# A change to a kernel

A Trainium2 kernel in raw Bass. Each change is traced through the code before it is run; then its result is given, and at the end why.

## The inputs

From the reference program:

~~~python
kernel_name = 'mk_gnn_preln_d2_gnn_r32_a3cde5'
~~~

The reference program's inputs, by name, type and shape:

~~~text
x: float32 [3125, 128]
src: int32 [100000]
dst: int32 [100000]
edge_weight: float32 [100000]
L0_gnn_ln1_g: float32 [128]
L0_gnn_ln1_b: float32 [128]
L0_gnn_W_head: float32 [128, 128]
L0_gnn_W_tail: float32 [128, 128]
L0_gnn_W_ent: float32 [128, 128]
L0_gnn_attn: float32 [1, 8, 16]
L0_gnn_ln2_g: float32 [128]
L0_gnn_ln2_b: float32 [128]
L0_gnn_W_ff1: float32 [512, 128]
L0_gnn_b_ff1: float32 [512]
L0_gnn_W_ff2: float32 [128, 512]
L0_gnn_b_ff2: float32 [128]
L1_gnn_W0: float32 [128, 128]
L1_gnn_b0: float32 [128]
L1_gnn_W1: float32 [128, 128]
L1_gnn_b1: float32 [128]
L1_gnn_W2: float32 [128, 128]
L1_gnn_b2: float32 [128]
~~~

## The kernel

This version passes the check below. Parts that the changes do not touch are left out, as marked.

~~~python
from contextlib import ExitStack
import concourse.bass as bass
from concourse import mybir
F32 = mybir.dt.float32
BF16 = mybir.dt.bfloat16
I32 = mybir.dt.int32
ALU = mybir.AluOpType
ACT = mybir.ActivationFunctionType
AX = mybir.AxisListType
P = 128
N_NODES = 3125
N_EDGES = 100000
F = 128
BN = 125
NB = N_NODES // BN
HEADS, HD = 8, 16
D_FF = 4 * F
FFC = D_FF // P
HOPS, ALPHA, SLOPE, EPS = 5, 0.15, 0.2, 1e-5
LAYERS = 3
TILES = -(-N_EDGES // P)
CHUNKS = 16
ITEM_COUNT = N_EDGES // P + NB
G = 4
SLOTS = 4
PER_ITER = G * SLOTS
ITEMS = -(-ITEM_COUNT // PER_ITER) * PER_ITER
ITERS = ITEMS // PER_ITER
GROUPS = ITERS * SLOTS
CI = ITEMS // CHUNKS
L = CI * P
GB = -(-GROUPS // P)
KB = -(-ITEMS // P)
BANK = 512
# ... lines 35 to 40 stand in the diff
AHEAD = SLOTS - 1
TABLES = HOPS - 1
WN = 5
WINDOWS = N_NODES // WN
# ... lines 45 to 56 left out
RING = 5
# ... lines 58 to 63 left out
ROUND = 1.5 * 2.0 ** 23
# ... lines 65 to 76 left out
def bank_buckets(k):
    return k * BPB, min(NB, (k + 1) * BPB)
PARTS = ((0, (BANKS + 1) // 2), ((BANKS + 1) // 2, BANKS))
def part_buckets(part):
    return part[0] * BPB, min(NB, part[1] * BPB)
def gnn_stack(nc, a, out):
    ctx = ExitStack()
    with ctx:
        def sb(name, shape, dt=F32):
            return ctx.enter_context(nc.sbuf_tensor(name, shape, dt))
        def sem(name):
# ... lines 88 to 96 stand in the diff
        packed = [dram(f"packed{k}", (TILES * P, 4)) for k in range(SORT_PASSES)]
        item_bucket_d = dram("item_bucket_d", (KB * P,), I32)
        item_key_d = dram("item_key_d", (CHUNKS, KB * P // CHUNKS, P))
        adj = dram("adj", (P, WINDOWS + WIN_SPARE, ROW))
        win_d = dram("win_d", (WIN_ITEMS,))
        cols_d = dram("cols_d", (P, 3 * WIN_ITEMS))
        dinv_d = dram("dinv_d", (N_NODES,))
# ... lines 104 to 107 left out
        h0 = sb("h0", [P, NB, F])
# ... lines 109 to 112 left out
        ex_it = sb("ex_it", [P, ITEMS, HEADS])
# ... lines 114 to 122 left out
        w_raw = raw[:, 0:3 * F].rearrange("p (k f) -> p k f", f=F)
        w_qkv = sb("w_qkv", [P, 3 * F])
        ff1_raw = raw[:, 3 * F:3 * F + D_FF].rearrange("p (c f) -> p c f", f=F)
        ff1_t = sb("ff1_t", [P, D_FF])
        ff2_raw = raw[:, 3 * F + D_FF:3 * F + 2 * D_FF]
        ff2_t = sb("ff2_t", [P, FFC, F])
        w_gcn = sb("w_gcn", [P, LAYERS, F])
        b_ff1 = sb("b_ff1", [P, FFC])
        rowvec = sb("rowvec", [P, 6, F])
        G1, B1, G2, B2, BFF2, ATTN = range(6)
        b_gcn = sb("b_gcn", [P, LAYERS])
# ... lines 134 to 157 left out
        U = sb("U", [P, 3 * L])
# ... lines 159 to 161 left out
        KEY_MAIN = L - P
        key = U[:, 0:KEY_MAIN]
        key_last = sb("key_last", [P, P])
        at = [0]
# ... lines 166 to 170 left out
        x_sb, na, nb_pad = node
        nb_ = nb_pad[:, 0:NB]
# ... lines 173 to 176 left out
        ga_wide = ga_flat.rearrange("p (s g f) -> p s g f", s=SLOTS, g=G)
# ... lines 178 to 183 left out
        dloc_b = hT[:, BN * G // 2:BN * G // 2 + KB * P // 2].bitcast(BF16)
        item_deg = ex_it[:].rearrange("p i h -> p (i h)")[:, 0:GB * BN * G].rearrange("p (k n g) -> p k n g", k=GB, g=G)
        dst_all = ga_flat[:, 0:TILES].bitcast(I32)
        dst_next = hT[:, TILES:2 * TILES].bitcast(I32)
        dst_allf = hT[:, 0:TILES]
        dst_allw = hT[:, 2 * TILES:3 * TILES]
        row_all = U[:, 0:3 * KB * P].bitcast(I32).rearrange("p (k n) -> p k n", k=KB)
# ... lines 191 to 196 stand in the diff
            n = shape[0] if len(shape) == 1 else shape[0] * shape[1]
            sort_at[0] += n
            assert sort_at[0] <= 2 * NB * F
            v = U[:, sort_at[0] - n:sort_at[0]]
            return v if len(shape) == 1 else v.rearrange("p (t c) -> p t c", c=shape[1])
        edges = sort_part(TILES, 4)
        s_raw = sort_part(TILES)
        s_digit = sort_part(TILES)
# ... lines 205 to 250 left out
        win_out = sem("win_out")
# ... lines 252 to 271 left out
        consts_in = sem("consts_in")
        dst_in = sem("dst_in")
        x_in = sem("x_in")
        masks_set = sem("masks_set")
# ... lines 276 to 280 left out
        rows_ready = sem("rows_ready")
# ... lines 282 to 286 left out
        key_out = sem("key_out")
        key_in = sem("key_in")
# ... lines 289 to 303 left out
        edges_copied = sem("edges_copied")
# ... lines 305 to 319 left out
        got_first = [sem(f"got_first{k}") for k in range(SLOTS)]
# ... lines 321 to 326 stand in the diff
        gcn_done = sem("gcn_done")
        msgs_ready = sem("msgs_ready")
        groups_done = sem("groups_done")
        step_link = sem("step_link")
# ... lines 331 to 339 left out
        table_out = sem("table_out")
# ... lines 341 to 357 left out
        x_again = sem("x_again")
# ... lines 359 to 373 left out
        def cut(*at):
            return list(zip(at[:-1], at[1:]))
        def msgs_before(s):
            return GROUPS + 1 + 2 * s * GROUPS
        def item_of(r, k, ahead=0):
            return r * PER_ITER + (k + ahead) * G
# ... lines 380 to 383 left out
        WIN_COUNT_AT, WIN_GATHER_AT, WIN_ROWS_AT, WIN_TURN_AT, WIN_OUT_AT = 8, 14, 22, 26, 31
        KEY_LOAD_AT, KEY_AT, KEY_AT2 = 33, 38, 40
        KEY_PER_ITER = CHUNKS // 4
        WHY_BOUNDED = "a count of the NB bounds at or below the item"
        WHY_WINDOWS = "a window or a spare row after them"
        def buckets_of(pe, i):
            _, b = nc.values_load_multi_w_load_instructions(bucket_row[0:1, bass.ds(i, G)], engines=(pe.engine,),
# ... lines 391 to 396 left out
        def turned_rows(v):
# ... lines 398 to 403 stand in the diff
        def _(sp):
            in_rows = {n: a[n][0:TILES * P].rearrange("(p t) -> p t", p=P) for n in FIELDS}
            sp.dma_start(dst_all, in_rows["dst"]).then_inc(dst_in, 16)
# ... lines 407 to 429 stand in the diff
                for n in range(SORT_PASSES):
                    sp.wait_ge(sort_moved, 16 * TILES * (n + 1))
                    sp.dma_start(edges, packed[n].rearrange("(p t) c -> p t c", p=P)).then_inc(sort_in, 16)
                sp.wait_ge(sort_split, 1)
# ... lines 434 to 459 stand in the diff
                                 allow_slow_non_contiguous=True).then_inc(win_out, 16)
                    sp.wait_ge(win_cols, 4)
# ... lines 462 to 477 stand in the diff
                        sp.dma_start(edge_fe[:, bass.ds(item_of(r, k), G), :],
                                     ga_wide[:, k, :, F:2 * F]).then_inc(stored[k], 16)
            sp.wait_ge(shares_ready, EXP_PARTS)
            for k in range(SLOTS):
                sp.wait_ge(stored[k], 16 * (ITERS + (k == SLOTS - 1)))
            with sp.Fori(0, ITERS) as r:
                for k in range(SLOTS):
                    sp.wait_ge(groups_done, r * SLOTS + (k + 1))
                    sp.dma_start(ga[:, k], edge_fe[:, bass.ds(item_of(r, k), G), :]).then_inc(loaded[k], 16)
# ... lines 487 to 489 left out
            for n in range(HOPS):
                if n:
                    with sp.Fori(0, BUILD_ITERS) as r:
                        for u in range(BSLOTS):
                            _, to = nc.values_load_multi_w_load_instructions(
                                target[0:1, bass.ds(win_item(n, r, u), BG)], engines=(sp.engine,), min_val=0,
                                max_val=WINDOWS + WIN_SPARE - 1, skip_runtime_bounds_check_because=WHY_WINDOWS)
                            sp.wait_ge(acc_ready, r * BSLOTS + (steps_before(n) + u + 2))
                            for j in range(BG):
# ... lines 499 to 508 stand in the diff
            sp.dma_start(dinv_d.rearrange("(b p) -> p b", p=BN), dinv[0:BN],
                         allow_slow_non_contiguous=True).then_inc(dinv_out, 16)
            buckets_d = adj[:, 0:WINDOWS, :].rearrange("p (q w) c -> p q (w c)", q=NB)
            def load_bucket(u, q):
                sp.dma_start(ring[u], buckets_d[:, bass.ds(q, 1), :].rearrange("p q c -> p (q c)")
                             ).then_inc(adj_in[u], 16)
            sp.wait_ge(hops_done, 1)
            for u in range(RING):
                if u == 3:
                    sp.wait_ge(dinv_out, 16)
                    sp.dma_start(dinv_row, dinv_d.partition_broadcast(P)).then_inc(dinv_in, 16)
                    sp.wait_ge(x_used, 1)
                if u == 4:
                    sp.wait_ge(ff2_done, BANKS)
                load_bucket(u, u)
            for n in range(LAYERS):
# ... lines 525 to 529 left out
                for r0, r1, ahead in passes:
                    with sp.Fori(r0, r1) as r:
# ... lines 532 to 534 left out
            for k in range(BANKS):
                b0, b1 = bank_buckets(k)
# ... lines 537 to 543 stand in the diff
            pool.wait_ge(masks_set, 1)
            pool.affine_select(out=ident[:], in_=ident[:], compare_op=ALU.not_equal, fill=1.0, base=0,
# ... lines 546 to 548 left out
            pool.iota(item_t[:], pattern=[[P, KB]], base=0, channel_multiplier=1).then_inc(masks_set, 1)
# ... lines 550 to 555 left out
            pool.iota(grp_i[:, 0, :].rearrange("p (k g) -> p k g", g=G), pattern=[[G * P, GB], [1, G]],
                      base=G * (P - 1), channel_multiplier=-G).then_inc(masks_set, 1)
# ... lines 558 to 563 stand in the diff
                          allow_small_or_imprecise_dtypes=True).then_inc(sort_masks, 1)
                pool.memset(s_lower, 1.0).then_inc(sort_masks, 1)
# ... lines 566 to 568 left out
                for n in range(SORT_PASSES):
                    with pool.Fori(0, TILES) as r:
                        pool.wait_ge(sort_ranked, r + (n * TILES + 1))
# ... lines 572 to 574 left out
                pool.wait_ge(sort_moved, 16 * TILES * SORT_PASSES)
# ... lines 576 to 578 left out
            for k in range(KB):
                pool.indirect_dma_start(row_all[:, k, :], None, tiles,
                                        bass.IndirectOffsetOnAxis(ap=item_t[:, k:k + 1], axis=0)).then_inc(rows_in, 16)
            def gather_pass(before, table, to, r0=0, r1=ITERS):
                with pool.Fori(r0, r1) as r:
                    for k in range(SLOTS):
                        pool.wait_ge(staged, r * SLOTS + (before + k + 1))
                        pool.sem_inc(begun, 1)
                        for j in range(G - (k == SLOTS - 1 and r0 >= FULL_ITERS)):
                            landed = got if table is tab_he else (got_first, got_second, got, got)[j]
                            pool.indirect_dma_start(
                                to[:, k, j, :], None, table,
                                bass.IndirectOffsetOnAxis(ap=stage[:, k, j:j + 1], axis=0)).then_inc(landed[k], 16)
            pool.wait_ge(table_out, 2 * 16)
            gather_pass(0, tab_he, ga_wide, 0, WIN_GATHER_AT)
            pool.wait_ge(win_known, 1)
            for k in range(KW):
                pool.indirect_dma_start(win_all[:, k, :].bitcast(I32), None, tiles,
                                        bass.IndirectOffsetOnAxis(ap=win_t[:, k:k + 1], axis=0)).then_inc(win_rows_in, 16)
# ... lines 598 to 618 left out
            chain(g.tensor_copy(wrow[0:1, WIN_ITEMS - 1:], wtmp[:, WIN_ITEMS - 1:]))
            chain(g.tensor_tensor(wtmp, wtmp, wrow[0:1], ALU.subtract))
# ... lines 621 to 627 stand in the diff
        def _(act):
            def std(n, part=(0, BANKS)):
                c0, c1 = part_buckets(part)
                act.wait_ge(var_ready, n)
                nc.scalar.activation(stat[0:BN, 2, c0:c1], stat[0:BN, 1, c0:c1], ACT.Sqrt).then_inc(std_ready, 1)
            def turn_out(n, part):
                for k in range(*part):
                    b0, b1 = bank_buckets(k)
                    act.wait_ge(turned, n * BANKS + k + 1)
                    nc.scalar.copy(hT[:, b0 * BN:b1 * BN], bank(k, (b1 - b0) * BN)).then_inc(turned_out, 1)
            def stage_group(r, k, ahead=0):
                to = (k + ahead) % SLOTS
                nc.scalar.copy(stage[:, to, :], src_it[:, bass.ds(item_of(r, k, ahead), G)]).then_inc(staged, 1)
            def stage_pass(s):
                with act.Fori(0, ITERS) as r:
# ... lines 643 to 648 stand in the diff
                turn_out(0, part_)
                if n == 0:
                    for v, to in enumerate((dloc, w_it)):
                        act.wait_ge(rows_turned, v + 1)
                        nc.scalar.copy(to[:], turned_rows(v)).then_inc(items_ready, 1)
            for q, (b0, b1) in enumerate(PROJ):
                act.wait_ge(proj_done, q + 1)
                for col, to in ((0, na), (2, x_sb)):
                    nc.scalar.copy(to[0:BN, b0:b1, :], proj_view(q, col)).then_inc(proj_out, 1)
# ... lines 658 to 665 left out
            def score_groups(r0, r1):
                with act.Fori(r0, r1) as r:
                    for k in range(SLOTS):
                        act.wait_ge(hot_turned, r * SLOTS + (k + 1))
                        nc.scalar.copy(hot_t[:, k % 2], bank(k % 2)[0:BN].rearrange("p (g e) -> p g e", g=G)
                                       ).then_inc(hot_t_out, 1)
                        act.wait_ge(scores_done, r * SLOTS + (SLOTS + k))
                        act.wait_ge(stored[(k + AHEAD) % SLOTS], r * 16 + 16)
                        stage_group(r, k, AHEAD)
            score_groups(0, WIN_TURN_AT)
            for n in range(4):
# ... lines 677 to 683 stand in the diff
                j0, j1 = n * BPB, min(CI, (n + 1) * BPB)
                act.wait_ge(score_turned, n + 1)
                nc.scalar.copy(e_sc[:, j0 * P:j1 * P], bank(n % BANKS, (j1 - j0) * P)).then_inc(score_out, 1)
            for n in range(EXP_PARTS):
                act.wait_ge(shifted, n + 1)
                w = L // EXP_PARTS
# ... lines 690 to 695 left out
            for n in range(EXP_PARTS):
                act.wait_ge(shifted, EXP_PARTS + n + 1)
# ... lines 698 to 708 stand in the diff
                    nc.scalar.activation(dinv[0:BN], dinv[0:BN], ACT.Sqrt).then_inc(std_ready, 1)
            std(5, PARTS[0])
            turn_out(1, PARTS[0])
            std(6, PARTS[1])
            for part_ in PARTS:
                if part_[0]:
                    turn_out(1, part_)
                for q in range(*part_):
                    b0, b1 = bank_buckets(q)
# ... lines 718 to 720 left out
                    for c in range(FFC):
                        act.wait_ge(ff1_done, q * FFC + c + 1)
                        nc.scalar.activation(ffa[:, c, 0:n], bank(c, n), ACT.Relu,
                                             bias=b_ff1[:, c:c + 1]).then_inc(ff1_out, 1)
# ... lines 725 to 727 left out
            for n in range(LAYERS):
                with act.Fori(0, NB // RING) as r:
                    for u in range(RING):
                        act.wait_ge(conv_scaled, r * RING + (n * NB + u + 1))
                        nc.scalar.activation(turned_q[:, u, :], turned_q[:, u, :],
                                             ACT.Relu if n < LAYERS - 1 else ACT.Identity,
                                             bias=b_gcn[:, n:n + 1]).then_inc(conv_out, 1)
        @block.tensor
        def _(pe):
# ... lines 737 to 763 left out
            def turn(n, rows_, part):
                pe.wait_ge(h_ready, len(PARTS) * n + PARTS.index(part) + 1)
                for k in range(*part):
                    b0, b1 = bank_buckets(k)
# ... lines 768 to 778 left out
            with pe.If(pe.value_load(disorder[0:1, 0:1], min_val=0, max_val=TILES * P) != 0):
                pe.wait_ge(sort_masks, 3)
                for n in range(SORT_PASSES):
                    pe.wait_ge(sort_counted, n + 1)
                    nc.tensor.matmul(bank(0, RADIX), ones[:], s_count, start=True, stop=True).then_inc(sort_summed, 1)
                    with pe.Fori(0, TILES) as r:
                        pe.wait_ge(sort_hot, r + (n * TILES + 1))
                        nc.tensor.matmul(bank(1, RADIX), s_lower, s_hot, start=True, stop=True)
                        nc.tensor.matmul(bank(2, RADIX), ones[:], s_hot, start=True, stop=True).then_inc(sort_prefix, 1)
                pe.wait_ge(sort_ranked, TILES * SORT_PASSES)
            pe.wait_ge(consts_in, 16 * LOADS)
            for k in range(3):
                nc.tensor.transpose(bank(0)[:, k * F:(k + 1) * F], w_raw[:, k, :], ident[:])
            for c in range(FFC):
                nc.tensor.transpose(bank(1)[:, c * P:(c + 1) * P], ff1_raw[:, c, :], ident[:])
            for c in range(FFC):
                t = nc.tensor.transpose(bank(2)[:, c * F:(c + 1) * F], ff2_raw[:, c * P:(c + 1) * P], ident[:])
# ... lines 796 to 804 stand in the diff
                t.then_inc(rows_turned, 1)
            pe.wait_ge(items_ready, 2)
            turn(0, na, PARTS[1])
            pe.wait_ge(turned_out, BANKS)
            pe.wait_ge(src_ready, 1)
            for q, (b0, b1) in enumerate(PROJ):
# ... lines 811 to 819 left out
            pe.wait_ge(slide_set, 1)
# ... lines 821 to 837 left out
            def score_groups(r0, r1):
                with pe.Fori(r0, r1) as r:
                    for k in range(SLOTS):
                        pe.wait_ge(msgs_ready, r * SLOTS + (k + 1))
                        for j in range(G):
                            t = nc.tensor.transpose(bank(k % 2)[0:BN, j * P:(j + 1) * P], hot[:, k, j, :], ident[:])
                        t.then_inc(hot_turned, 1)
                        buckets = buckets_of(pe, item_of(r, k))
                        pe.wait_ge(hot_t_out, r * SLOTS + (k + 1))
                        pe.wait_ge(scores_done, r * SLOTS + (SLOTS + k - 1))
                        for j, b in enumerate(buckets):
                            mm = nc.tensor.matmul(bank(2 + k % 2)[:, j * F:(j + 1) * F], hot_t[:, k % 2, j, :],
                                                  nb_pad[0:BN, bass.ds(b, 1), :].rearrange("p b f -> p (b f)"),
                                                  start=True, stop=True)
                        mm.then_inc(tails_ready, 1)
# ... lines 853 to 868 left out
            pe.wait_ge(scores_done, SLOTS + GROUPS)
            by_chunk = ex_it[:].rearrange("p (j c) h -> p j (c h)", c=CHUNKS)
            for n in range(-(-CI // BPB)):
                if n >= BANKS:
                    pe.wait_ge(score_out, n - BANKS + 1)
# ... lines 874 to 885 left out
            for n in range(-(-CI // BPB)):
# ... lines 887 to 889 left out
                if n >= BANKS:
                    pe.wait_ge(exp_out, n - BANKS + 1)
# ... lines 892 to 896 left out
            for n in range(HOPS):
                if n:
                    pe.wait_ge(sums_out, n * BANKS)
                clear(range(BANKS))
                sum_pass(n)
            for part_ in PARTS:
# ... lines 903 to 905 left out
                pe.wait_ge(turned_out, BANKS + part_[1])
                for q in range(*part_):
                    b0, b1 = bank_buckets(q)
# ... lines 909 to 925 left out
            for k in range(BANKS):
                pe.wait_ge(turned_out, 2 * BANKS + k + 1)
                b0, b1 = bank_buckets(k)
# ... lines 929 to 932 left out
            pe.wait_ge(table_ready, 1 + BANKS)
# ... lines 934 to 956 left out
        def _(dve):
            count = [0]
            def link(ins):
                count[0] += 1
                ins.then_inc(dve_link, 1)
                dve.wait_ge(dve_link, count[0])
# ... lines 963 to 965 left out
            def layernorm(to, x, scratch, n, part=(0, BANKS)):
                c0, c1 = part_buckets(part)
                to, x, scratch = (y[0:BN, c0:c1] for y in (to, x, scratch))
# ... lines 969 to 1029 left out
            def message_groups(s, r0, r1):
                with dve.Fori(r0, r1) as r:
                    for k in range(SLOTS):
                        dve.wait_ge(got_first[k], led_at(s, r))
                        dve.wait_ge(got_second[k], led_at(s, r))
                        dve.wait_ge(got[k], got_at(s, r, k, r0))
# ... lines 1036 to 1046 left out
            def sort_edges():
# ... lines 1048 to 1058 left out
                for n in range(SORT_PASSES):
# ... lines 1060 to 1071 left out
                    steps, before = [0], sort_count[0]
                    STEPS = 8 + 4 * (n == 0)
                    with dve.Fori(0, TILES) as r:
                        def step(ins):
                            steps[0] += 1
                            ins.then_inc(sort_link, 1)
                            dve.wait_ge(sort_link, r * STEPS + (before + steps[0]))
# ... lines 1079 to 1081 left out
                        dve.wait_ge(sort_prefix, r + (n * TILES + 1))
# ... lines 1083 to 1101 left out
                        dve.wait_ge(sort_moved, r * 16 + 16 * (n * TILES + 1))
# ... lines 1103 to 1109 left out
            dve.sem_inc(scores_done, SLOTS)
# ... lines 1111 to 1145 left out
            v.tensor_scalar(item_t[:], item_f[:, 2, :], float(TILES - 1), None, ALU.min).then_inc(tiles_known, 1)
# ... lines 1147 to 1149 left out
            link(v.scalar_tensor_tensor(out=grp_f[:, 0, :], in0=grp_f[:, 1, :], scalar=float(CI),
# ... lines 1151 to 1154 left out
            link(v.tensor_reduce(grp_f[:, 1, :], grp_hot[:], AX.X, ALU.add))
            tt(grp_hot[:], grp_f[:, 1, :].unsqueeze(2).to_broadcast(by_group),
               thr[:, 0, 0:NB].unsqueeze(1).to_broadcast(by_group), ALU.is_equal)
            dve.wait_ge(weights_turned, 1)
# ... lines 1159 to 1165 stand in the diff
            for n, part_ in enumerate(PARTS):
                c0, c1 = part_buckets(part_)
                layernorm(na, h0, nb_, 2 + n, part_)
                tt(na[0:BN, c0:c1], na[0:BN, c0:c1], over_nodes(G1, c1 - c0), ALU.mult)
                v.tensor_tensor(na[0:BN, c0:c1], na[0:BN, c0:c1], over_nodes(B1, c1 - c0), ALU.add).then_inc(h_ready, 1)
                if n == 0:
# ... lines 1172 to 1180 stand in the diff
            for q, (b0, b1) in enumerate(PROJ):
                dve.wait_ge(proj_out, 2 * (q + 1))
                v.tensor_copy(nb_[0:BN, b0:b1, :], proj_view(q, 1)).then_inc(tails_out, 1)
                v.tensor_scalar(fe_a[0:BN, b0:b1, :], proj_view(q, 2), ALPHA, None,
# ... lines 1185 to 1187 left out
            dve.wait_ge(key_out, 16 * (P // CHUNKS))
# ... lines 1189 to 1191 left out
            with dve.Fori(0, ITERS) as r:
                for k in range(SLOTS):
                    dve.wait_ge(hots_used, r * SLOTS + (k + 1))
                    v.tensor_tensor(hot_b[:, k], dloc_b[:, bass.ds(item_of(r, k), G)].unsqueeze(1).to_broadcast([P, BN, G]),
# ... lines 1196 to 1200 left out
            link(v.tensor_scalar(log_deg[0:BN], log_deg[0:BN], 1.0 / HD, None, ALU.mult))
            v.tensor_tensor(nb_[0:BN, 0:NB], nb_[0:BN, 0:NB], over_f(log_deg[0:BN]), ALU.mult).then_inc(scaled, 1)
# ... lines 1203 to 1208 stand in the diff
                        onehots(hot, r, k, 1).then_inc(msgs_ready, 1)
                        heads = ga_wide[:, k, :, 0:F]
                        dve.wait_ge(got[k], got_at(0, r, k, r0))
# ... lines 1212 to 1228 stand in the diff
            run_deg, before_deg = stat[0:BN, 0, :], stat[0:BN, 1, :]
            link(v.tensor_tensor_scan(run_deg, ones[0:BN, 0:NB], deg_n[0:BN], 0.0, ALU.mult, ALU.add))
# ... lines 1231 to 1250 left out
            v.tensor_scalar(win_t[:], win_it[:], float(TILES - 1), None, ALU.min).then_inc(win_known, 1)
# ... lines 1252 to 1265 left out
            dve.wait_ge(key_in, 16 * 2 * CHUNKS)
            link(v.memset(gap[:], 0.0))
            tt(gap[:, 1:half], key[:, 1:half], key[:, 0:half - 1], ALU.not_equal)
            score_groups(KEY_AT, KEY_AT2)
            tt(gap[:, half:KEY_MAIN], key[:, half:], key[:, half - 1:KEY_MAIN - 1], ALU.not_equal)
            tt(gap[:, KEY_MAIN:KEY_MAIN + 1], key_last[:, 0:1], key[:, KEY_MAIN - 1:], ALU.not_equal)
            tt(gap[:, KEY_MAIN + 1:L], key_last[:, 1:], key_last[:, :-1], ALU.not_equal)
            link(v.tensor_scalar(gap[:], gap[:], -BIG, None, ALU.mult))
            score_groups(KEY_AT2, FULL_ITERS)
            link(v.tensor_reduce(ends[:, 1:2], gap[:, 0:L], AX.X, ALU.min))
# ... lines 1276 to 1281 stand in the diff
            dve.sem_inc(key_free, 1)
            dve.wait_ge(score_out, -(-CI // BPB))
            def scan_carried(n, to, gaps, data, last, back, summing=False):
                none = 0.0 if summing else -BIG
                ops = (ALU.mult, ALU.add) if summing else (ALU.add, ALU.max)
                link(v.tensor_tensor_scan(to, gaps, data, none, *ops))
                v.tensor_copy(ends[:, 0:1], last).then_inc(ends_ready, 1)
                dve.wait_ge(ends_turned, n + 1)
                link(v.tensor_copy(rows[:], small[0:1, 0:4 * P].rearrange("o (k c h) -> o k h c", k=4, h=HEADS)))
# ... lines 1291 to 1293 left out
                gates, new, run, cut = (carry[0:1, k, :].rearrange("o (h c) -> o h c", h=HEADS) for k in range(4))
# ... lines 1295 to 1304 left out
                if summing:
                    link(v.tensor_scalar(cut, cut, -1.0, 1.0, ALU.mult, ALU.add))
                    v.tensor_tensor(to_col, cut, run, ALU.mult).then_inc(carry_ready, 1)
# ... lines 1308 to 1328 left out
            for n in range(-(-CI // BPB)):
                j0, j1 = n * BPB, min(CI, (n + 1) * BPB)
                dve.wait_ge(exp_turned, n + 1)
                v.tensor_copy(ex_it[:, j0 * CHUNKS:j1 * CHUNKS, :].rearrange("p i h -> p (i h)"),
                              bank(n % BANKS, (j1 - j0) * P)).then_inc(exp_out, 1)
            dve.wait_ge(exp_out, -(-CI // BPB))
            dve.sem_inc(acc_ready, 1)
            for n in range(HOPS):
# ... lines 1337 to 1348 left out
                for k in range(BANKS):
                    b0, b1 = bank_buckets(k)
                    v.tensor_tensor(na[0:BN, b0:b1], bank(k, (b1 - b0) * F)[0:BN].rearrange("p (b f) -> p b f", f=F),
                                    fe_a[0:BN, b0:b1], ALU.add).then_inc(sums_out, 1)
                dve.wait_ge(sums_out, (n + 1) * BANKS)
# ... lines 1354 to 1356 left out
                if n == HOPS - 2:
                    dve.wait_ge(std_ready, 4)
                    link(v.reciprocal(dinv[0:BN], dinv[0:BN]))
# ... lines 1360 to 1366 stand in the diff
                tt(nb_[0:BN, c0:c1], nb_[0:BN, c0:c1], over_nodes(G2, c1 - c0), ALU.mult)
                v.tensor_tensor(nb_[0:BN, c0:c1], nb_[0:BN, c0:c1], over_nodes(B2, c1 - c0), ALU.add).then_inc(h_ready, 1)
            tt(h0[0:BN], na[0:BN], x_sb[0:BN], ALU.add)
            tt(h0[0:BN], h0[0:BN], over_nodes(BFF2), ALU.add)
            dve.sem_inc(x_used, 1)
            for q in range(BANKS):
                b0, b1 = bank_buckets(q)
                dve.wait_ge(ff2_done, q + 1)
                v.tensor_tensor(h0[0:BN, b0:b1, :], h0[0:BN, b0:b1, :],
                                bank(4 + q % 2, (b1 - b0) * F)[0:BN].rearrange("p (b f) -> p b f", f=F),
                                ALU.add).then_inc(ff2_out, 1)
            dve.wait_ge(ff2_out, BANKS)
            for n, part_ in enumerate(PARTS):
                c0, c1 = part_buckets(part_)
                layernorm(na, h0, nb_, 7 + n, part_)
                v.tensor_scalar(na[0:BN, c0:c1], na[0:BN, c0:c1], 0.0, None, ALU.max).then_inc(h_ready, 1)
            for k in range(BANKS):
                b0, b1 = bank_buckets(k)
# ... lines 1385 to 1390 left out
            def add_loops(n, r, u):
                dve.wait_ge(adj_in[u % RING], r * 16 + 16 * (n * (NB // RING) + u // RING + 1))
                own = cells_of(u % RING)[:, :, bass.ds(r * RING + u, 1), :].rearrange("p w b d -> p w (b d)")
# ... lines 1394 to 1399 left out
            def next_rows(n, r, u):
                dve.wait_ge(next_done, r * RING + (n * NB + u + 1))
                to = (na, nb_)[n % 2][0:BN, bass.ds(r * RING + u, 1), :].rearrange("p b f -> p (b f)")
# ... lines 1403 to 1437 left out
~~~

## The check

Each version is built for the chip and then run in the instruction-level simulator with its race detector on. The run must end, and the outputs must be finite and agree with the reference within bounds. A version can fail by a data race, a semaphore race, a deadlock, NaN or inf, wrong values, a read of memory that it has not written, or a refusal by the build. The simulator fills memory that was never written with NaN and refuses most reads of bytes that still belong to an earlier tile. The race detector takes semaphore waits and drains, with what follows from them, as order. Queue order serves between TensorE's matmuls and transposes, except in the row-tile case below; on another engine it does not order a compute instruction's write after an earlier compute instruction's read, whatever the distance. It also counts as data races, when nothing orders them, two engines on one PSUM bank and 32-partition quadrant, reads included; two matmuls from different row tiles of one tiling mode into one bank and quadrant; and two Pool instructions in which different Q7 cores both read or both write the same 16 partitions, the cores being counted from each operand's start partition. A wait on an engine's compute instruction covers its earlier compute instructions. Most reads of SBUF or PSUM bytes last written under another tensor's name are refused, padding included.

## Change 1, to the kernel above

~~~diff
--- before.py
+++ after.py
@@ -35,6 +35,8 @@
 BPB = BANK // F
 BANKS = -(-NB // BPB)
 BIG = 1e30
+EVEN = BN // 16 * 16
+EVEN_TILES = TILES // 16 * 16
 PAD_ITEMS = ITEMS - ITEM_COUNT
 FULL_ITERS = ITERS - PAD_ITEMS
 assert PAD_ITEMS < CI and CI == ITERS
@@ -88,9 +90,9 @@
             return ctx.enter_context(nc.semaphore(name))
         def dram(name, shape, dt=F32):
             return nc.dram_tensor(name, shape, dt, kind="Internal").ap()
-        tab_he = dram("tab_he", (N_NODES, 2 * F))
+        tab_he = dram("tab_he", (P * NB, 2 * F))
         edge_fe = dram("edge_fe", (P, ITEMS, F))
-        tab_f = dram("tab_f", (N_NODES, F))
+        tab_f = dram("tab_f", (P * NB, F))
         FIELDS = ("src", "dst", "edge_weight")
         srt = dram("sorted", (TILES, len(FIELDS), P), I32)
         plain = [dram("sorted_" + n, (TILES, P), I32) for n in FIELDS]
@@ -191,6 +193,7 @@
         row_i = [row_all[:, :, n * P:(n + 1) * P] for n in range(2)]
         row_w = U[:, 0:3 * KB * P].rearrange("p (k n) -> p k n", k=KB)[:, :, 2 * P:3 * P]
         row_f = [ga_flat[:, TILES + k * KB * P:TILES + (k + 1) * KB * P].rearrange("p (k e) -> p k e", e=P) for k in range(3)]
+        row_b = nb_.rearrange("p b f -> p (b f)")[:, 0:KB * P].rearrange("p (k e) -> p k e", e=P)
         assert 3 * KB * P <= NB * F and TILES + 3 * KB * P <= SLOTS * G * 2 * F
         sort_at = [0]
         def sort_part(*shape):
@@ -321,6 +324,7 @@
         got_second = [sem(f"got_second{k}") for k in range(SLOTS)]
         zeros_set = sem("zeros_set")
         slide_set = sem("slide_set")
+        rest_set = sem("rest_set")
         scores_done = sem("scores_done")
         tails_out = sem("tails_out")
         sums_out = sem("sums_out")
@@ -398,6 +402,8 @@
             return ps[:, (4, 6, 0)[v] * BANK:(4, 6, 0)[v] * BANK + KB * P]
         def nodes_of(table):
             return table.rearrange("(b p) f -> p b f", p=BN)
+        def rows_of(table):
+            return table.rearrange("(p b) f -> p b f", p=P)
         LOADS = 3 + 3 + LAYERS + 6 + LAYERS
         block = ctx.enter_context(nc.Block())
         @block.sync
@@ -407,23 +413,12 @@
             sp.dma_start(dst_next, a["dst"][1:TILES * P + 1].rearrange("(p t) -> p t", p=P)).then_inc(dst_in, 16)
             for k, n in enumerate(FIELDS):
                 of = a[n] if n != "edge_weight" else a[n].bitcast(I32)
-                sp.dma_start(srt[:, k, :], of[0:TILES * P].rearrange("(t e) -> t e", e=P)).then_inc(edges_copied, 16)
-            sp.dma_start(h0[0:BN], nodes_of(a["x"])).then_inc(x_in, 16)
-            loads = [(w_raw[:, k, :], a[n]) for k, n in enumerate(("L0_gnn_W_head", "L0_gnn_W_tail", "L0_gnn_W_ent"))]
-            loads += [(ff1_raw[:], a["L0_gnn_W_ff1"].rearrange("(c p) f -> p c f", p=P)),
-                      (ff2_raw[:], a["L0_gnn_W_ff2"]),
-                      (b_ff1[:], a["L0_gnn_b_ff1"].rearrange("(c p) -> p c", p=P))]
-            loads += [(w_gcn[:, k, :], a[f"L1_gnn_W{k}"]) for k in range(LAYERS)]
-            for k, n in ((G1, "L0_gnn_ln1_g"), (B1, "L0_gnn_ln1_b"), (G2, "L0_gnn_ln2_g"), (B2, "L0_gnn_ln2_b"),
-                         (BFF2, "L0_gnn_b_ff2")):
-                loads.append((rowvec[:, k, :], a[n].partition_broadcast(P)))
-            loads.append((rowvec[:, ATTN, :], a["L0_gnn_attn"].rearrange("a h d -> (a h d)").partition_broadcast(P)))
-            loads += [(b_gcn[:, k:k + 1], a[f"L1_gnn_b{k}"].rearrange("(p o) -> p o", o=1)) for k in range(LAYERS)]
-            assert len(loads) == LOADS
-            for to, of in loads:
-                sp.dma_start(to, of, allow_slow_non_contiguous=True).then_inc(consts_in, 16)
+                for t0, t1 in ((0, EVEN_TILES), (EVEN_TILES, TILES)):
+                    sp.dma_start(srt[t0:t1, k, :], of[t0 * P:t1 * P].rearrange("(t e) -> t e", e=P)
+                                 ).then_inc(edges_copied, 16)
             sp.wait_ge(order_known, 1)
-            sp.wait_ge(edges_copied, 16 * 3)
+            sp.wait_ge(rest_set, 1)
+            sp.wait_ge(edges_copied, 16 * 6)
             with sp.If(sp.value_load(disorder[0:1, 0:1], min_val=0, max_val=TILES * P) != 0):
                 sp.dma_start(s_raw.bitcast(I32), in_rows["src"]).then_inc(sort_in, 16)
                 sp.dma_start(s_digit, in_rows["edge_weight"]).then_inc(sort_in, 16)
@@ -434,26 +429,26 @@
                 for k, v in enumerate((s_raw, s_digit, dst_allw)):
                     sp.dma_start(plain[k].rearrange("t e -> (t e)").rearrange("(p t) -> p t", p=P),
                                  v.bitcast(I32)).then_inc(edges_copied, 16)
-                sp.wait_ge(edges_copied, 16 * 6)
+                sp.wait_ge(edges_copied, 16 * 9)
                 for k in range(len(FIELDS)):
                     sp.dma_start(srt[:, k, :], plain[k]).then_inc(edges_copied, 16)
-                sp.wait_ge(edges_copied, 16 * 9)
+                sp.wait_ge(edges_copied, 16 * 12)
             sp.sem_inc(edges_sorted, 1)
             sp.wait_ge(tiles_known, 1)
             sp.dma_start(item_bucket_d.rearrange("(k p) -> p k", p=P), item_b[:],
                          allow_slow_non_contiguous=True).then_inc(bucket_out, 16)
             sp.wait_ge(bucket_out, 16)
             sp.dma_start(bucket_row[:], item_bucket_d.rearrange("(a n) -> a n", a=1)).then_inc(bucket_in, 16)
-            sp.wait_ge(rows_ready, 3)
+            sp.wait_ge(rows_ready, 2)
             steps = P // CHUNKS
             for n in range(steps):
                 sp.dma_start(item_key_d.rearrange("c (k n) e -> n c k e", n=steps)[n],
                              row_f[1][n * CHUNKS:(n + 1) * CHUNKS]).then_inc(key_out, 16)
             sp.sem_inc(stored[SLOTS - 1], 16)
             sp.wait_ge(table_ready, 1)
-            sp.dma_start(nodes_of(tab_he[:, 0:F]), na[0:BN]).then_inc(table_out, 16)
-            sp.dma_start(nodes_of(tab_he[:, F:2 * F]), x_sb[0:BN]).then_inc(table_out, 16)
-            for r0, r1 in cut(0, WIN_OUT_AT, *range(KEY_LOAD_AT, KEY_LOAD_AT + 5), FULL_ITERS, ITERS):
+            sp.dma_start(rows_of(tab_he[:, 0:F]), na).then_inc(table_out, 16)
+            sp.dma_start(rows_of(tab_he[:, F:2 * F]), x_sb).then_inc(table_out, 16)
+            for r0, r1 in cut(0, WIN_OUT_AT, FULL_ITERS, ITERS):
                 if r0 == WIN_OUT_AT:
                     sp.wait_ge(win_known, 1)
                     sp.dma_start(win_d.rearrange("(k p) -> p k", p=P), win_f[:, 0, :],
@@ -462,16 +457,6 @@
                     for n in range(3):
                         sp.dma_start(cols_d[:, n * WIN_ITEMS:(n + 1) * WIN_ITEMS].rearrange("p (k e) -> p k e", e=P),
                                      win_to[n]).then_inc(win_out, 16)
-                if r0 == KEY_LOAD_AT:
-                    sp.wait_ge(key_out, 16 * steps)
-                    sp.wait_ge(win_out, 64)
-                if KEY_LOAD_AT <= r0 < KEY_LOAD_AT + 4:
-                    for c in range((r0 - KEY_LOAD_AT) * KEY_PER_ITER, (r0 - KEY_LOAD_AT + 1) * KEY_PER_ITER):
-                        own = item_key_d[c].rearrange("r e -> (r e)")
-                        sp.dma_start(key[c * HEADS:(c + 1) * HEADS, :],
-                                     own[0:KEY_MAIN].partition_broadcast(HEADS)).then_inc(key_in, 16)
-                        sp.dma_start(key_last[c * HEADS:(c + 1) * HEADS, :],
-                                     own[KEY_MAIN:L].partition_broadcast(HEADS)).then_inc(key_in, 16)
                 with sp.Fori(r0, r1) as r:
                     for k in range(SLOTS):
                         sp.wait_ge(got[k], got_at(0, r, k, r0))
@@ -499,10 +484,9 @@
                                 sp.dma_start(adj[:, bass.ds(to[j], 1), :].rearrange("p w c -> p (w c)"),
                                              win_acc[:, u, j, :]).then_inc(acc_out[u], 16)
                 if n < HOPS - 1:
-                    for k in range(BANKS):
-                        b0, b1 = bank_buckets(k)
-                        sp.wait_ge(sums_out, n * BANKS + k + 1)
-                        sp.dma_start(nodes_of(tab_f)[:, b0:b1], na[0:BN, b0:b1]).then_inc(table_out, 16)
+                    b0, b1 = part_buckets(PARTS[0])
+                    sp.wait_ge(sums_out, n * BANKS + PARTS[0][1])
+                    sp.dma_start(rows_of(tab_f)[:, b0:b1], na[:, b0:b1]).then_inc(table_out, 16)
             for u in range(BSLOTS):
                 sp.wait_ge(acc_out[u], 16 * BG * (BUILD_HOPS * BUILD_ITERS + 1))
             sp.wait_ge(dinv_ready, 1)
@@ -537,7 +521,7 @@
                 sp.wait_ge(next_out, (LAYERS - 1) * NB + b1)
                 sp.dma_start(nodes_of(out)[:, b0:b1], na[0:BN, b0:b1]).then_inc(y_out, 16)
             sp.wait_ge(y_out, 16 * BANKS)
-            sp.wait_ge(table_out, 16 * (2 + TABLES * BANKS))
+            sp.wait_ge(table_out, 16 * (2 + TABLES * len(PARTS)))
         @block.gpsimd
         def _(pool):
             pool.memset(ident[:], 0.0).then_inc(masks_set, 1)
@@ -558,6 +542,8 @@
             pool.memset(slide[:], 0.0).then_inc(masks_set, 1)
             pool.wait_ge(masks_set, MASKS)
             pool.memset(slide[:, P - 1:P], 1.0).then_inc(slide_set, 1)
+            pool.memset(U[P - 32:P, 0:2 * NB * F], 0.0).then_inc(rest_set, 1)
+            pool.wait_ge(rest_set, 1)
             pool.wait_ge(order_known, 1)
             with pool.If(pool.value_load(disorder[0:1, 0:1], min_val=0, max_val=TILES * P) != 0):
                 pool.iota(s_iota, pattern=[[1, RADIX]], base=0, channel_multiplier=0,
@@ -621,7 +607,7 @@
             chain(g.tensor_tensor(of_steps[1], of_steps[1], spares, ALU.add))
             g.tensor_copy(target[:], wtmp).then_inc(targets_ready, 1)
             for s in range(1, HOPS):
-                pool.wait_ge(table_out, 16 * (2 + s * BANKS))
+                pool.wait_ge(table_out, 16 * (2 + s * len(PARTS)))
                 for r0, r1 in cut(0, FULL_ITERS, ITERS):
                     gather_pass(staged_before(s), tab_f, ga, r0, r1)
         @block.scalar
@@ -643,6 +629,21 @@
                     for k in range(SLOTS):
                         act.wait_ge(groups_done, r * SLOTS + (s * GROUPS + k + 1))
                         stage_group(r, k)
+            for p0, p1 in ((0, EVEN), (EVEN, BN)):
+                act.dma_start(h0[p0:p1], nodes_of(a["x"])[p0:p1]).then_inc(x_in, 16)
+            loads = [(w_raw[:, k, :], a[n]) for k, n in enumerate(("L0_gnn_W_head", "L0_gnn_W_tail", "L0_gnn_W_ent"))]
+            loads += [(ff1_raw[:], a["L0_gnn_W_ff1"].rearrange("(c p) f -> p c f", p=P)),
+                      (ff2_raw[:], a["L0_gnn_W_ff2"]),
+                      (b_ff1[:], a["L0_gnn_b_ff1"].rearrange("(c p) -> p c", p=P))]
+            loads += [(w_gcn[:, k, :], a[f"L1_gnn_W{k}"]) for k in range(LAYERS)]
+            for k, n in ((G1, "L0_gnn_ln1_g"), (B1, "L0_gnn_ln1_b"), (G2, "L0_gnn_ln2_g"), (B2, "L0_gnn_ln2_b"),
+                         (BFF2, "L0_gnn_b_ff2")):
+                loads.append((rowvec[:, k, :], a[n].partition_broadcast(P)))
+            loads.append((rowvec[:, ATTN, :], a["L0_gnn_attn"].rearrange("a h d -> (a h d)").partition_broadcast(P)))
+            loads += [(b_gcn[:, k:k + 1], a[f"L1_gnn_b{k}"].rearrange("(p o) -> p o", o=1)) for k in range(LAYERS)]
+            assert len(loads) == LOADS
+            for to, of in loads:
+                act.dma_start(to, of, allow_slow_non_contiguous=True).then_inc(consts_in, 16)
             std(1)
             for n, part_ in enumerate(PARTS):
                 std(2 + n, part_)
@@ -677,7 +678,18 @@
                 act.wait_ge(win_turned, n + 1)
                 nc.scalar.copy(win_to[n], ps[:, 4 * BANK:4 * BANK + WIN_ITEMS].rearrange("p (k e) -> p k e", e=P)
                                ).then_inc(win_cols, 1)
-            score_groups(WIN_TURN_AT, ITERS)
+            for r0, r1 in cut(WIN_TURN_AT, *range(KEY_LOAD_AT, KEY_LOAD_AT + 5), ITERS):
+                if r0 == KEY_LOAD_AT:
+                    act.wait_ge(key_out, 16 * (P // CHUNKS))
+                    act.wait_ge(win_out, 64)
+                if KEY_LOAD_AT <= r0 < KEY_LOAD_AT + 4:
+                    for c in range((r0 - KEY_LOAD_AT) * KEY_PER_ITER, (r0 - KEY_LOAD_AT + 1) * KEY_PER_ITER):
+                        own = item_key_d[c].rearrange("r e -> (r e)")
+                        act.dma_start(key[c * HEADS:(c + 1) * HEADS, :],
+                                      own[0:KEY_MAIN].partition_broadcast(HEADS)).then_inc(key_in, 16)
+                        act.dma_start(key_last[c * HEADS:(c + 1) * HEADS, :],
+                                      own[KEY_MAIN:L].partition_broadcast(HEADS)).then_inc(key_in, 16)
+                score_groups(r0, r1)
             act.wait_ge(key_free, 1)
             act.wait_ge(win_out, 64)
             for n in range(-(-CI // BPB)):
@@ -698,11 +710,15 @@
                 nc.scalar.activation(e_sc[:, n * w:(n + 1) * w], e_sc[:, n * w:(n + 1) * w],
                                      ACT.Exp).then_inc(shares_ready, 1)
             act.wait_ge(exp_out, -(-CI // BPB))
-            act.dma_start(x_sb[0:BN], nodes_of(a["x"])).then_inc(x_again, 16)
+            for p0, p1 in ((0, EVEN), (EVEN, BN)):
+                act.dma_start(x_sb[p0:p1], nodes_of(a["x"])[p0:p1]).then_inc(x_again, 16)
             act.wait_ge(win_out, 64)
             act.dma_start(wrow, win_d.partition_broadcast(P)).then_inc(wrow_in, 16)
             act.dma_start(U[:, cols_at:cols_at + 3 * WIN_ITEMS], cols_d).then_inc(cols_in, 16)
             for s in range(1, HOPS):
+                b0, b1 = part_buckets(PARTS[1])
+                act.wait_ge(sums_out, s * BANKS)
+                act.dma_start(rows_of(tab_f)[:, b0:b1], na[:, b0:b1]).then_inc(table_out, 16)
                 stage_pass(s)
                 if s == 1:
                     act.wait_ge(var_ready, 4)
@@ -796,9 +812,10 @@
             t.then_inc(weights_turned, 1)
             pe.wait_ge(weights_ready, 3)
             turn(0, na, PARTS[0])
-            pe.wait_ge(rows_ready, 2)
+            pe.wait_ge(rows_ready, 1)
             for v, rows_ in enumerate((row_f[2], row_w, row_f[0])):
                 if v == 2:
+                    pe.wait_ge(rows_ready, 3)
                     pe.wait_ge(turned_out, PARTS[0][1])
                 for k in range(KB):
                     t = nc.tensor.transpose(turned_rows(v)[:, k * P:(k + 1) * P], rows_[:, k, :], ident[:])
@@ -1159,7 +1176,8 @@
             v.tensor_copy(w_qkv[:], bank(0, 3 * F)).then_inc(weights_ready, 1)
             v.tensor_copy(ff1_t[:], bank(1)).then_inc(weights_ready, 1)
             v.tensor_copy(ff2_t[:].rearrange("p c f -> p (c f)"), bank(2)).then_inc(weights_ready, 1)
-            dve.wait_ge(x_in, 16)
+            dve.wait_ge(x_in, 32)
+            dve.wait_ge(rest_set, 1)
             dve.wait_ge(edges_sorted, 1)
             layernorm(h0, h0, na, 1)
             link(v.tensor_scalar(h0[0:BN], h0[0:BN], 0.0, None, ALU.max))
@@ -1172,9 +1190,16 @@
                     dve.wait_ge(rows_in, KB * 16)
                     v.tensor_tensor(row_f[2], row_i[1], item_f[:, 3, :].unsqueeze(2).to_broadcast([P, KB, P]),
                                     ALU.subtract).then_inc(rows_ready, 1)
-                    v.tensor_copy(row_f[0], row_i[0]).then_inc(rows_ready, 1)
                     v.scalar_tensor_tensor(out=row_f[1], in0=row_i[1], scalar=float(KEY), op0=ALU.mult,
                                            in1=item_f[:, 1, :].unsqueeze(2).to_broadcast([P, KB, P]),
+                                           op1=ALU.add).then_inc(rows_ready, 1)
+                    link(v.tensor_copy(row_f[0], row_i[0]))
+                    link(v.tensor_scalar(row_b, row_f[0], -(BN - 1) / 2, 1.0 / BN, ALU.add, ALU.mult))
+                    link(v.tensor_scalar(row_b, row_b, ROUND, None, ALU.add))
+                    link(v.tensor_scalar(row_b, row_b, -ROUND, None, ALU.add))
+                    link(v.scalar_tensor_tensor(out=row_f[0], in0=row_b, scalar=-float(BN), in1=row_f[0], op0=ALU.mult,
+                                                op1=ALU.add))
+                    v.scalar_tensor_tensor(out=row_f[0], in0=row_f[0], scalar=float(NB), in1=row_b, op0=ALU.mult,
                                            op1=ALU.add).then_inc(rows_ready, 1)
             dve.wait_ge(rows_turned, 3)
             v.tensor_copy(src_it[:], turned_rows(2)).then_inc(src_ready, 1)
@@ -1203,6 +1228,11 @@
             attn_ps = bank(7, F)
             link(v.tensor_copy(attn_ps, rowvec[:, ATTN, :]))
             onehots(hot, 0, 0).then_inc(msgs_ready, 1)
+            def reduce_scores(r, k):
+                dve.wait_ge(step_link, r * (3 * SLOTS) + (3 * k + 3))
+                v.tensor_reduce(ex_it[:, bass.ds(item_of(r, k), G), :],
+                                ga_wide[:, k % SLOTS, :, 0:F].rearrange("p g (h d) -> p g h d", h=HEADS),
+                                AX.X, ALU.add).then_inc(scores_done, 1)
             def score_groups(r0, r1):
                 with dve.Fori(r0, r1) as r:
                     for k in range(SLOTS):
@@ -1212,17 +1242,16 @@
                         dve.wait_ge(tails_ready, r * SLOTS + (k + 1))
                         v.tensor_tensor(heads, heads, bank(2 + k % 2).rearrange("p (g f) -> p g f", g=G),
                                         ALU.mult).then_inc(step_link, 1)
+                        if k or r0:
+                            reduce_scores(r, k - 1)
                         dve.wait_ge(step_link, r * (3 * SLOTS) + (3 * k + 1))
                         v.scalar_tensor_tensor(out=heads, in0=heads, scalar=SLOPE, in1=heads, op0=ALU.mult,
                                                op1=ALU.max).then_inc(step_link, 1)
                         dve.wait_ge(step_link, r * (3 * SLOTS) + (3 * k + 2))
                         v.tensor_tensor(heads, heads, attn_ps.unsqueeze(1).to_broadcast([P, G, F]),
                                         ALU.mult).then_inc(step_link, 1)
-                        dve.wait_ge(step_link, r * (3 * SLOTS) + (3 * k + 3))
-                        v.tensor_reduce(ex_it[:, bass.ds(item_of(r, k), G), :],
-                                        heads.rearrange("p g (h d) -> p g h d", h=HEADS),
-                                        AX.X, ALU.add).then_inc(scores_done, 1)
-            score_groups(0, WIN_COUNT_AT)
+            score_groups(0, 1)
+            score_groups(1, WIN_COUNT_AT)
             ends_at, ends_i, junk = win_tmp
             dve.wait_ge(table_out, 32)
             by_window = ends_at.rearrange("p (b j) -> p b j", j=WPB)
@@ -1276,6 +1305,7 @@
             link(v.tensor_copy(ends[:, 2:3], key[:, 0:1]))
             link(v.tensor_copy(ends[:, 3:4], key_last[:, P - 1:P]))
             score_groups(FULL_ITERS, ITERS)
+            reduce_scores(ITERS - 1, SLOTS - 1)
             dve.wait_ge(scores_done, SLOTS + GROUPS)
             for k in range(SLOTS):
                 dve.wait_ge(stored[k], 16 * (ITERS + (k == SLOTS - 1)))
@@ -1360,7 +1390,7 @@
                     v.tensor_tensor(dinv[0:BN], dinv[0:BN], w_deg[0:BN], ALU.mult).then_inc(dinv_ready, 1)
             dve.sem_inc(hops_done, 1)
             tt(na[0:BN], na[0:BN], h0[0:BN], ALU.add)
-            dve.wait_ge(x_again, 16)
+            dve.wait_ge(x_again, 32)
             for n, part_ in enumerate(PARTS):
                 c0, c1 = part_buckets(part_)
                 layernorm(nb_, na, h0, 5 + n, part_)
~~~

### Trace

1. Hunks in order.
- `EVEN` = 112; `EVEN_TILES` = 768 (`TILES` = 782).
- `tab_he`, `tab_f` grow to 3200 rows.
- New `row_b`, a view of `nb_`, 896 columns (`KB` = 7, `ITEMS` = 816).
- New semaphore `rest_set`; new view `rows_of`.
- SP: `srt` copies split into 6 DMAs; x and weight loads leave; `edges_copied` counts 6/9/12; `rows_ready` wait 3→2.
- SP: table stores take all 128 partitions of `na`, `x_sb`; key loads leave.
- SP: hop store covers `PARTS[0]` only; `table_out` counts use `len(PARTS)`.
- Pool: memset `U[96:128, 0:6400]`, increments `rest_set`.
- ACT: x and weight loads, key loads, split `x_again`, `PARTS[1]` hop store.
- PE: `rows_ready` waits 1, then 3.
- DVE: `x_in` 32, `rest_set`, index remap, `reduce_scores` delayed one group, `x_again` 32.

2. DMA counts. `edges_copied` gets 6×16 = 96 before its wait, then 144 and 192 in the sort branch. Each wait is a full total and the next DMAs are issued after it. `x_in` and `x_again` are 2×16 = 32. `consts_in` keeps `LOADS` DMAs. `key_in` gets 16 chunks × 2 × 16, matching `16 * 2 * CHUNKS`. All DMAs issue from SP or ACT with no cast added.

3. Are partitions 125–127 written before the 128-partition stores? The memset covers 6400 columns, two blocks of `NB*F` = 3200. The carving of `node` is left out; the assert `3 * KB * P <= NB * F` beside `row_all` in `U` fits `x_sb` and `na` being those blocks under the name `U`. The start partition 96 is a quadrant start, and the operand is SBUF, legal for Pool.
 Order: DVE passes `wait_ge(rest_set, 1)` before `layernorm(h0, h0, na, 1)`. SP passes it before the sort loads and before `edges_sorted`. Pool waits on it before its own iota and gathers into `row_all`. ACT's writes to `na`, `x_sb` follow `proj_done`, downstream of DVE's `h_ready`. DVE's use of `U` before that wait is in lines left out. On the printed lines the memset precedes every writer.

4. Stale rows in the tables. Table row p·25+b for p ≥ 125 is 3125..3199. The largest remapped index is 124·25+24 = 3124, so those rows are stored and never gathered.

5. Remap. The nearest integer to (s−62)/125: s=0 gives −0.496→0; s=124 gives 0.496→0; s=125 gives 0.504→1; s=3124 gives 24.496→24. The margin 0.004 exceeds fp32 error. Then s−125b = p, and p·25+b matches `"(p b) f"`. Each step is linked. `row_b` overwrites `nb_`, the scratch of `layernorm(na, h0, nb_, 2, ...)`; the later `tt` links cover those reads, assuming `tt` links, its body being left out. The `PARTS[1]` layernorm uses columns from 16·128 = 2048, clear of 0..896. The later `tensor_copy` into `nb_` follows `rows_turned` 3, downstream of `rows_ready` 3.

6. `rows_ready`: 1 is `row_f[2]`, 2 is `row_f[1]`, 3 is `row_f[0]`. PE reads `row_f[2]` and `row_w` after 1, which follows `rows_in`. SP reads `row_f[1]` after 2. PE reads `row_f[0]` after 3. Each reader waits for its own writer.

7. Delayed reduce. At (r, k=0) it calls `reduce_scores(r, -1)`: wait 12r, item 16r−4, slot −1 % 4 = 3. That is the last group of trip r−1, whose third `step_link` increment is 12r. In `score_groups(0, 1)`, k=0 skips it. The total is 3 + 50×4 + 1 = 204 = `GROUPS`, so `SLOTS + GROUPS` is reached.

8. Can the delay deadlock? Let g = 4r+k. `scores_done` reaches 4+g once reduce g−1 is done. DVE issues that reduce after the waits `got` g and `tails_ready` g+1.
 - PE for group g waits for `scores_done` ≥ 4+g−1, reduce g−2, issued in DVE's group g−1. Available.
 - PE also waits for `hot_t_out` g+1. ACT gives it after finishing group g−1, which waited for 4+g−1. Available.
 - The gather for g was staged in ACT's group g−3.
 ACT's group g then stages g+3 into slot (g−1)%4 after reduce g−1, the last reader of those heads. Bank 2+k%2 was last read by the multiply of g−2, earlier on DVE than reduce g−2. No cycle forms among the printed waits.

9. Key loads on ACT. On SP they came after `win_out` 64 and after SP's waits on `got`. `key` is `U[:, 0:6400]`, the bytes of `win_to` or the tables' sources. ACT keeps the `key_out` and `win_out` waits. `win_out` 64 needs SP at trip 31, which needs only gathers up to trip 30; ACT staged those before trip 33. The reads of `na`, `x_sb` by the table stores finish at `table_out` 32, which DVE waits for at trip 8, and ACT waits on later `scores_done`. DVE's window work before `KEY_LOAD_AT` is partly left out.

10. Hop stores: the count. Per hop SP adds 16 and ACT adds 16. Pool waits for 16(2+2s): 64 at s=1, 160 at s=4. The next hop's stores need `sums_out` of that hop, which follows Pool's gathers, so no later increment fills the count. ACT's store at s waits for `sums_out` ≥ 7s, the end of hop s−1, matching SP's n = s−1. SP waits for 7n+4, banks 0..3, buckets 0..16.

11. Hop stores: overlap. SP writes columns b 0..16 of each row group and ACT writes 16..25, disjoint bytes. Overwriting `tab_f` follows `sums_out`, after all gathers were consumed by DVE. The next write of `na` follows gathers that waited for `table_out`.

12. Partitions 125–127 in the hop stores. These now read `na[125:128]`, last written as `e_sc` contents or by ACT's DMAs. `act.dma_start(U[:, cols_at:...], cols_d)` and `wrow` write all partitions; their placement is left out. Hop 0's write of `na[0:BN]` already had to follow any such writer over the same columns, and the stores follow that write through `sums_out`. Later writers of `na` come after `table_out`. At s=1 the store is issued before `stage_pass(1)`; `sums_out` 7 needs nothing from that pass, since hop 0 loads from `edge_fe`. Lines 1354–1356 after `dve.wait_ge(sums_out, ...)` are left out.

13. First table store. `x_sb[125:128]` holds `row_all` bytes in columns 0..2688 and zeros beyond, written via `rows_in` long before `table_ready`. The integer patterns are small, and the table rows stored from these partitions are unread by compute.

14. ACT's head. The 20 loads wait on nothing and come before `std(1)`; the removed SP block carried no waits. The split `x_again` loads follow `exp_out` as before.

15. Weighing. Counts, indices and the delayed reduce close on printed waits. The riskiest new access is the 128-partition store of `na` and `x_sb`, closed by the memset with `wait_ge(rest_set, 1)` and by `sums_out`. The remaining exposure is a race with `U` users in lines left out, then an unwritten read if `na` lies outside the memset. The forecast is a pass.

Verdict before the run: it passes the check (chance of passing: 66 in 100).

### Result

The version failed with a data race.

~~~text
RaceCondition: Serialization hazard (Pool instruction with Q7 core 6 writing SBUF partitions 96-111 then Pool instruction with Q7 core 0 writing SBUF partitions 96-111): the earlier instruction is Pool instruction #15 and engine Pool is only synchronized with Pool instructions through #14 when the current instruction issues; two Q7 cores both reading, or both writing, the same 16 SBUF partitions at the same time can corrupt data and hang the Pool engine (seen on trn2 hardware). Make the Pool engine wait for the earlier instruction's completion before it issues the current one.
Earlier instruction:
I-913 :  PL Memset wait:S[masks_set]>=9 out=[dt.bfloat16@slide_set+127:[[255, 128], [1, 1]]] mode=Const constant=16256  update:S[slide_set]++1
Current instruction:
I-914 :  PL Memset out=[dt.float32@U_set+1880064:[[19584, 32], [1, 6400]]] mode=Const constant=0  update:S[rest_set]++1
~~~

## Trying a fix

The message pairs two Pool memsets. The earlier, I-913, is Pool instruction #15: `pool.memset(slide[:, P - 1:P], 1.0)`, which waits for `masks_set` 9 and increments `slide_set`. Starting at partition 0, its partitions 96-111 belong to Q7 core 6. The current one, I-914, is the added `pool.memset(U[P - 32:P, 0:2 * NB * F], 0.0)`; its offset 1880064 is 96 times the row of 19584. Counted from start partition 96, core 0 writes partitions 96-111. The `masks_set` wait orders Pool only through #14, and the two writes need no common bytes to clash. A repair must supply #15's completion before I-914 issues, which `slide_set` at 1 signals. The wait belongs directly before the added memset; the `rest_set` wait after it already guards later Pool work.

~~~diff
--- before.py
+++ after.py
@@ -543,4 +543,5 @@
             pool.wait_ge(masks_set, MASKS)
             pool.memset(slide[:, P - 1:P], 1.0).then_inc(slide_set, 1)
+            pool.wait_ge(slide_set, 1)
             pool.memset(U[P - 32:P, 0:2 * NB * F], 0.0).then_inc(rest_set, 1)
             pool.wait_ge(rest_set, 1)
~~~

Pool now waits for its own memset of `slide`, so every Pool instruction through #15 has finished before the one on partitions 96-127 issues. `slide_set` gets its single increment earlier in the same queue, so the wait cannot deadlock and no count changes. The remaining risk is a second fault hidden by this early stop: a left-out user of `U` beside the memset, or the moved key loads and hop stores. The printed waits cover those, so a pass is more likely than not. Chance of passing: 77 in 100.

The patched version passed the check.

The run confirms that the added wait removes the reported hazard and that no second fault stops the check; the patched version was not run on a chip. It cures the fault, keeps all of the change, and gives up only the overlap of the two Pool memsets. The forecast's "The printed waits cover those" goes too far: printed waits cannot vouch for left-out users of `U`.

## Why change 1 failed

The rule that decides the case stands in the check's text: the cores are counted from each operand's start partition, and two of them may not both write the same 16 partitions unordered, even in different tensors. Before the change no Pool memset that starts at partition 96 was printed after the `slide` memset.

The Trainium skill, GPSIMD Engine Reference, agrees that consecutive Pool instructions are no barrier between cores. On a chip. Whether the two cores meet depends on timing, and the failing version was not run on one.

The trace in hindsight. Step 3 stopped too early with a sentence that is true as far as it goes: "The start partition 96 is a quadrant start, and the operand is SBUF, legal for Pool." It treated the start partition as a question of legality, then checked order forward: "On the printed lines the memset precedes every writer." No step looked at the preceding Pool instruction, printed in the same hunk, or asked which Q7 cores the two memsets use.

Step 15 therefore ranked the 128-partition stores as riskiest and took the memset for protection alone. Its "remaining exposure is a race with `U` users in lines left out" was false: the race was with the write of `slide`, on a printed line. The counts recount correctly: 96/144/192 for `edges_copied`, 204 reduces, 64 and 160 for `table_out`, and 20 loads, which are `LOADS` = 18 and two for x. The patched version keeps those lines unchanged and passed.

To carry over. When a change adds or moves a Pool instruction, count its Q7 cores from each operand's start partition and compare with the Pool instructions both before and after it. If different cores both write or both read the same 16 partitions, even of different tensors, look for a wait on Pool, before the later instruction, that covers the completion of the earlier one.
